# A change to a kernel

A Trainium2 kernel in Tile for eight cores. Each change is traced through the code before it is run; then its result is given, and at the end why.

## The inputs

From the reference program:

~~~python
kernel_name = 'mk_xattn_ffn_d2_seqx_r8_c8fb27'
~~~

The reference program's inputs, by name, type and shape, before any split over the cores:

~~~text
x: bfloat16 [64, 128, 128]
ctx_1024: bfloat16 [64, 120, 128]
L0_xattn_Wq: bfloat16 [128, 128]
L0_xattn_bq: bfloat16 [128]
L0_xattn_Wkv: bfloat16 [128, 256]
L0_xattn_bkv: bfloat16 [256]
L0_xattn_Wproj: bfloat16 [128, 128]
L0_xattn_bproj: bfloat16 [128]
L0_xattn_gq: bfloat16 [8]
L0_xattn_gk: bfloat16 [8]
L0_ffn_w1: bfloat16 [512, 128]
L0_ffn_conv_w: bfloat16 [512, 1, 3]
L0_ffn_conv_b: bfloat16 [512]
L0_ffn_w2: bfloat16 [128, 512]
L1_xattn_w1_w: bfloat16 [128, 128]
L1_xattn_w1_b: bfloat16 [128]
L1_xattn_w2_w: bfloat16 [128, 256]
L1_xattn_w2_b: bfloat16 [128]
L1_ffn_gate_w: bfloat16 [128, 8]
L1_ffn_Wg: bfloat16 [8, 128, 256]
L1_ffn_Wu: bfloat16 [8, 128, 256]
L1_ffn_Wd: bfloat16 [8, 256, 128]
~~~

## The kernel

This version passes the check below.

~~~python
import numpy as np
import concourse.bass as bass
import concourse.tile as tile
from concourse import mybir
ACT = mybir.ActivationFunctionType
ALU = mybir.AluOpType
AX = mybir.AxisListType
F32 = mybir.dt.float32
BF16 = mybir.dt.bfloat16
I32 = mybir.dt.int32
D = 128
SC = 120
BL = 8
NB = 4
NG = BL // NB
H = 16
HD = 8
HID = 512
E = 8
I2 = 256
MAGIC = 12582912.0
NPE = (4, 8)
SCORE_BOUND = 60.0
def input_shard_spec():
    sh = ("core_a", "core_b", "hbm")
    return {"x": (sh, None, None), "ctx_1024": (sh, None, None)}
def kernel(tc, ins, outs):
    nc = tc.nc
    out = outs[0]
    V, A, P, T = nc.vector, nc.scalar, nc.gpsimd, nc.tensor
    with (
        tc.sbuf_pool(name="const", bufs=1) as cp,
        tc.sbuf_pool(name="work0", bufs=2) as wp0,
        tc.sbuf_pool(name="work1", bufs=2) as wp1,
        tc.psum_pool(name="pmm0", bufs=2) as pmm0,
        tc.psum_pool(name="pmm1", bufs=2) as pmm1,
    ):
        wps, pmms = (wp0, wp1), (pmm0, pmm1)
        last = {}
        def after(inst, *names):
            for n in names:
                if n in last:
                    tc.add_manual_dep(inst.ins, last[n].ins.name, mybir.DependencyInfo(
                        mybir.DependencyClass.NoSync, mybir.DependencyReason.DATA), reason="table order")
            return inst
        def mm(g):
            return pmms[g].tile([128, 512], F32, name=f"mm{g}", tag="mm")
        def mmb(g):
            return pmms[g].tile([128, 1024], BF16, name=f"mmb{g}", tag="mm")
        def bc(ap, shape):
            return ap.broadcast_to(shape)
        nc.scalar.preload_act_table_set("natural_log_exp_and_others")
        ident = cp.tile([128, 128], BF16, name="ident")
        V.memset(ident[:], 1.0)
        P.affine_select(out=ident[:], in_=ident[:], compare_op=ALU.is_equal, fill=0.0,
                        base=0, pattern=[[-1, 128]], channel_multiplier=1)
        xin = cp.tile([128, BL, D], BF16, name="xin")
        xr = ins["x"].rearrange("b s d -> s b d")
        ctx = cp.tile([SC, BL, D], BF16, name="ctx")
        cr = ins["ctx_1024"].rearrange("b s d -> s b d")
        wkv = cp.tile([D, 2 * D], BF16, name="wkv")
        wq = cp.tile([D, D], BF16, name="wq")
        grow = cp.tile([1, 2, HD], BF16, name="grow")
        for i, nm in enumerate(("L0_xattn_gq", "L0_xattn_gk")):
            (nc.sync if i else nc.scalar).dma_start(out=grow[:, i, :], in_=ins[nm][:].unsqueeze(0))
        nc.sync.dma_start(out=xin[:, 0:NB, :], in_=xr[:, 0:NB, :])
        nc.scalar.dma_start(out=wkv[:], in_=ins["L0_xattn_Wkv"][:, :])
        nc.scalar.dma_start(out=ctx[:, 0:NB, :], in_=cr[:, 0:NB, :])
        nc.sync.dma_start(out=wq[:], in_=ins["L0_xattn_Wq"][:, :])
        brow = cp.tile([128, 5 * 512], BF16, name="brow")
        zrow = cp.tile([128, 512], BF16, name="zrow")
        V.memset(zrow[:], 0.0)
        V.memset(brow[:, 0:1536], 0.0)
        onesk = cp.tile([128, 128], BF16, name="onesk")
        V.memset(onesk[:], 0.0)
        V.memset(onesk[0:1, :], 1.0)
        V.memset(brow[:, 1536:2560], 0.0)
        def row(src, n, off, rep):
            nc.gpsimd.dma_start(
                out=brow[0:1, off:off + rep * n].rearrange("p (r n) -> p r n", r=rep),
                in_=src[:].unsqueeze(0).unsqueeze(0).broadcast_to([1, rep, n]),
            )
        row(ins["L0_xattn_bkv"], 256, 512, 2)
        row(ins["L0_xattn_bq"], 128, 0, 4)
        gqk = cp.tile([D, 2], BF16, name="gqk")
        for i, nm in enumerate(("L0_xattn_gq", "L0_xattn_gk")):
            nc.gpsimd.dma_start(
                out=gqk[:, i:i + 1],
                in_=ins[nm][:].unsqueeze(0).broadcast_to([H, HD]).unsqueeze(2),
            )
        hmask = cp.tile([128, 4], F32, name="hmask")
        msrc = np.zeros((128, 4), np.float32)
        for p in range(128):
            msrc[p, (p // HD) % 4] = 1.0
        nc.sync.dma_start(out=hmask[:], in_=nc.inline_tensor(msrc, name="hmask_src")[:, :])
        nc.sync.dma_start(out=xin[:, NB:, :], in_=xr[:, NB:, :])
        nc.scalar.dma_start(out=ctx[:, NB:, :], in_=cr[:, NB:, :])
        row(ins["L0_xattn_bproj"], 128, 1024, 4)
        row(ins["L0_ffn_conv_b"], 512, 1536, 1)
        row(ins["L1_xattn_w2_b"], 128, 2048, 4)
        bq4, bkv2, bproj4, convb, w2b4 = (brow[:, i * 512:(i + 1) * 512] for i in range(5))
        w1 = cp.tile([128, 4, D], BF16, name="w1")
        nc.sync.dma_start(out=w1[:], in_=ins["L0_ffn_w1"].rearrange("(c h) d -> h c d", h=128))
        wproj = cp.tile([D, D], BF16, name="wproj")
        nc.sync.dma_start(out=wproj[:], in_=ins["L0_xattn_Wproj"][:, :])
        w2 = cp.tile([128, HID], BF16, name="w2")
        nc.sync.dma_start(out=w2[:], in_=ins["L0_ffn_w2"][:, :])
        cw = cp.tile([128, 4, 3], BF16, name="cw")
        nc.sync.dma_start(out=cw[:], in_=ins["L0_ffn_conv_w"].rearrange("(c h) o k -> h c (o k)", h=128))
        l1w1 = cp.tile([D, D], BF16, name="l1w1")
        nc.sync.dma_start(out=l1w1[:], in_=ins["L1_xattn_w1_w"][:, :])
        l1b1 = cp.tile([D, 1], BF16, name="l1b1")
        nc.gpsimd.dma_start(out=l1b1[:], in_=ins["L1_xattn_w1_b"][:].unsqueeze(1))
        l1w2 = cp.tile([D, 2 * D], BF16, name="l1w2")
        nc.sync.dma_start(out=l1w2[:], in_=ins["L1_xattn_w2_w"][:, :])
        gw = cp.tile([D, E], BF16, name="gw")
        nc.sync.dma_start(out=gw[:], in_=ins["L1_ffn_gate_w"][:, :])
        selsrc = np.zeros((128, 4, 128), np.float32)
        for t in range(128):
            for k in range(2):
                selsrc[t, (t % 2) * 2 + k, 64 * k + t // 2] = 1.0
        sel32 = cp.tile([128, 4, 128], F32, name="sel32")
        nc.sync.dma_start(out=sel32[:], in_=nc.inline_tensor(selsrc.reshape(128, 512), name="sel_src")[:, :]
                          .rearrange("p (a b) -> p a b", a=4))
        wg = cp.tile([D, E, I2], BF16, name="wg")
        nc.sync.dma_start(out=wg[:], in_=ins["L1_ffn_Wg"].rearrange("e d i -> d e i"))
        wu = cp.tile([D, E, I2], BF16, name="wu")
        nc.sync.dma_start(out=wu[:], in_=ins["L1_ffn_Wu"].rearrange("e d i -> d e i"))
        wd = cp.tile([128, E, 2, D], BF16, name="wd")
        nc.sync.dma_start(out=wd[:], in_=ins["L1_ffn_Wd"].rearrange("e (c i) d -> i e c d", i=128))
        onesf = cp.tile([128, 128], F32, name="onesf")
        P.memset(onesf[:], 1.0)
        gvec = cp.tile([D, 1], F32, name="gvec")
        P.tensor_scalar(gvec[:], gqk[:, 0:1], float(1.0 / np.sqrt(HD)), None, op0=ALU.mult)
        P.tensor_tensor(out=gvec[:], in0=gvec[:], in1=gqk[:, 1:2], op=ALU.mult)
        vaug = cp.tile([SC, BL, H, HD + 1], BF16, name="vaug")
        P.memset(vaug[:, :, :, HD:HD + 1], 1.0)
        xqT = cp.tile([128, BL, 130], BF16, name="xqT")
        P.memset(xqT[:, :, 0:130:129], 0.0)
        sel = cp.tile([128, 4, 128], BF16, name="sel")
        esel = cp.tile([128, E, 128], BF16, name="esel")
        P.memset(esel[:], 1.0)
        P.affine_select(out=esel[:], in_=esel[:], compare_op=ALU.is_equal, fill=0.0,
                        base=0, pattern=[[-1, E], [0, 128]], channel_multiplier=1)
        gprod = cp.tile([1, HD], F32, name="gprod")
        V.scalar_tensor_tensor(out=gprod[:], in0=grow[:, 0, :], scalar=float(np.sqrt(HD)), in1=grow[:, 1, :],
                               op0=ALU.mult, op1=ALU.mult)
        bound = cp.tile([1, 1], F32, name="bound")
        V.tensor_reduce(out=bound[:], in_=gprod[:], axis=AX.X, op=ALU.max, apply_absolute_value=True)
        warm = mm(1)
        for _ in range(9):
            T.matmul(warm[:], lhsT=zrow[:, 0:128], rhs=zrow[:], start=True, stop=True)
        bound_reg = nc.values_load(bound[:].bitcast(I32))
        mhalf = cp.tile([128, NB], F32, name="mhalf")
        P.memset(mhalf[:], -0.5)
        magic = cp.tile([128, 1], F32, name="magic")
        V.memset(magic[:], MAGIC)
        epsc = cp.tile([128, 2], F32, name="epsc")
        V.memset(epsc[:, 0:1], 1e-5)
        V.memset(epsc[:, 1:2], 1e-6)
        def rsqrt_act(g, dst, src, ei, scale, n):
            p = dst.shape[0]
            t = wps[g].tile([128, 64], F32, name="rs_l", bufs=2)[:p, 0:n]
            A.activation(out=t, in_=src, func=ACT.Ln, bias=epsc[:p, ei:ei + 1], scale=scale)
            return A.activation(out=dst, in_=t, func=ACT.Exp, scale=-0.5)
        def ln_stats(g, xs, act=False):
            st = wps[g].tile([128, NB, 6], F32, name="ln_st")
            mv = wps[g].tile([128, NB, 2], F32, name="ln_mv")
            rstd = wps[g].tile([128, NB], F32, name="ln_rstd")
            for b in range(NB):
                V.bn_stats(out=st[:, b, :], in_=xs[:, b, :])
            for b in range(NB):
                V.bn_aggr(out=mv[:, b, :], in_=st[:, b, :])
            if act:
                rsqrt_act(g, rstd[:], mv[:, :, 1], 0, 1.0, NB)
            else:
                P.tensor_scalar(rstd[:], mv[:, :, 1], 1e-5, None, op0=ALU.add)
                P.tensor_tensor(out=rstd[:], in0=rstd[:], in1=mhalf[:], op=ALU.pow)
            return mv, rstd
        def ln_transposed(g, xs, name, first=False):
            mv, rstd = ln_stats(g, xs, first)
            xn = wps[g].tile([128, NB, D], BF16, name="xn", bufs=1)
            for b in range(NB):
                (P if b == NB - 1 and not first else V).tensor_scalar(xn[:, b, :], xs[:, b, :], mv[:, b, 0:1], rstd[:, b:b + 1],
                                                        op0=ALU.subtract, op1=ALU.mult)
            xnT = wps[g].tile([128, NB * 128], BF16, name=name, bufs=1)
            ps = mmb(g)
            for b in range(NB):
                T.transpose(ps[:, b * 128:(b + 1) * 128], xn[:, b, :], ident[:])
            cpy = (V.tensor_copy if first and g else A.copy)(out=xnT[:], in_=ps[:, 0:NB * 128])
            if first and g == 0:
                last["xnT"] = cpy
            return xnT
        ctxT = cp.tile([128, BL, SC], BF16, name="ctxT")
        KT = cp.tile([128, BL, SC], BF16, name="KT")
        kk = cp.tile([128, BL, SC], BF16, name="kk")
        cb = cp.tile([128, BL, SC], BF16, name="cb")
        P.memset(cb[:], 0.0)
        gTs = [cp.tile([128, NB * 128], BF16, name=f"gT{g}") for g in range(NG)]
        for gt in gTs:
            P.memset(gt[:], 0.0)
        cv = cp.tile([SC, BL, D], BF16, name="cv")
        def fl(t, g):
            return t[:, g * NB:(g + 1) * NB, :].rearrange("p b s -> p (b s)")
        def context(g):
            bs = range(g * NB, (g + 1) * NB)
            if g == 0:
                pt = psc[0].tile([128, 2, 1024], BF16, name="pt", tag="sc")
                pkk = psc[0].tile([128, 2, 512], F32, name="pkk", tag="sc")
            ps = pt[:, 0] if g == 0 else mmb(g)
            for i, b in enumerate(bs):
                T.transpose(ps[:, i * SC:(i + 1) * SC], ctx[:, b, :], ident[:SC, :SC])
            last["ctxT"] = A.copy(out=fl(ctxT, g), in_=ps[:, 0:NB * SC])
            khat = wps[g].tile([SC, NB, D], BF16, name="khat", bufs=1)
            ss = wps[g].tile([SC, NB * H], F32, name="kss")
            rk = wps[g].tile([SC, NB * H], F32, name="krk")
            pks = []
            for i0 in range(0, NB, 2):
                pk = pkk[:, i0 // 2] if g == 0 else mm(g)
                T.matmul(pk[:SC, :], lhsT=onesk[:, :SC], rhs=bkv2, start=True, stop=False, skip_group_check=True)
                for i in range(2):
                    T.matmul(pk[:SC, i * 256:(i + 1) * 256], lhsT=ctxT[:, g * NB + i0 + i, :], rhs=wkv[:],
                             start=False, stop=True, skip_group_check=True)
                pkv = pk[:SC, :].rearrange("p (b t h d) -> p b t h d", b=2, t=2, h=H)
                pks.append(pkv)
                sq = wps[g].tile([SC, 2, H, HD], F32, name="ksq")
                A.activation(out=sq[:], in_=pkv[:, :, 0], func=ACT.Square)
                A.copy(out=vaug[:, g * NB + i0:g * NB + i0 + 2, :, 0:HD], in_=pkv[:, :, 1])
                V.tensor_reduce(out=ss[:, i0 * H:(i0 + 2) * H], in_=sq[:].rearrange("p b h d -> p (b h) d"),
                                axis=AX.X, op=ALU.add)
            last["krk"] = rsqrt_act(g, rk[:], ss[:], 1, 1.0 / HD, NB * H)
            for i in range(NB):
                V.tensor_tensor(
                    out=khat[:, i, :].rearrange("p (h d) -> p h d", h=H),
                    in0=pks[i // 2][:, i % 2, 0],
                    in1=bc(rk[:, i * H:(i + 1) * H].unsqueeze(2), [SC, H, HD]), op=ALU.mult)
            ps = pt[:, 1] if g == 0 else mmb(g)
            for i, b in enumerate(bs):
                T.transpose(ps[:, i * SC:(i + 1) * SC], khat[:, i, :], ident[:SC, :SC])
            V.tensor_scalar(fl(KT, g), ps[:, 0:NB * SC], gvec[:, 0:1], None, op0=ALU.mult)
        inv_sqrt_d = float(1.0 / np.sqrt(D))
        def context_l1(g, l1w2T):
            bs = range(g * NB, (g + 1) * NB)
            cT = fl(ctxT, g)
            ps = mm(g)
            T.matmul(ps[:, 0:NB * SC], lhsT=l1w1[:], rhs=cT, start=True, stop=True)
            A.activation(out=fl(kk, g), in_=ps[:, 0:NB * SC], func=ACT.Copy, scale=inv_sqrt_d)
            ps = mm(g)
            T.matmul(ps[0:1, 0:NB * SC], lhsT=l1b1[:], rhs=cT, start=True, stop=True)
            A.activation(out=fl(cb, g)[0:1], in_=ps[0:1, 0:NB * SC], func=ACT.Copy, scale=inv_sqrt_d)
            ps = mm(g)
            for i, b in enumerate(bs):
                T.matmul(ps[:SC, i * 128:(i + 1) * 128], lhsT=ctxT[:, b, :], rhs=l1w2T[:, 1, :], start=True, stop=True)
            A.copy(out=fl(cv, g), in_=ps[:SC, 0:512])
        def prep_scales():
            def absmean(w, n, name):
                rs = cp.tile([128, 1], F32, name=name + "_rs")
                junk = wps[1].tile([128, 512], BF16, name="junk", bufs=1)
                after(A.activation(out=junk[:], in_=w, func=ACT.Abs, accum_out=rs[:]), "xnT" if name == "wm1" else "krk")
                ps = psc[0].tile([128, 2, 512], F32, name="wsum", tag="sc")
                T.matmul(ps[:, 0, 0:1], lhsT=onesf[:], rhs=rs[:], start=True, stop=True)
                m = cp.tile([128, 2], F32, name=name + "_m")
                V.tensor_scalar(m[:, 0:1], ps[:, 0, 0:1], 1.0 / n, 1e-5, op0=ALU.mult, op1=ALU.max)
                V.reciprocal(out=m[:, 1:2], in_=m[:, 0:1])
                return m
            w1f = w1[:].rearrange("p c d -> p (c d)")
            wm1 = absmean(w1f, HID * D, "wm1")
            wm2 = absmean(w2[:], HID * D, "wm2")
            return wm1, wm2
        def prep_ternary(wm1, wm2):
            def ternary(eng, w, m, name):
                t = cp.tile([128, 512], F32, name=name + "t")
                i = cp.tile([128, 512], BF16, name=name + "i")
                eng.tensor_scalar(t[:], w, m[:, 1:2], MAGIC, op0=ALU.mult, op1=ALU.add)
                eng.tensor_scalar(t[:], t[:], MAGIC + 1.0, MAGIC - 1.0, op0=ALU.min, op1=ALU.max)
                eng.tensor_scalar(i[:], t[:], MAGIC, None, op0=ALU.subtract)
                return i
            w1f = w1[:].rearrange("p c d -> p (c d)")
            w1i = ternary(V, w1f, wm1, "w1")
            w1j = cp.tile([128, 3, 512], BF16, name="w1j")
            for j in range(3):
                V.tensor_tensor(out=w1j[:, j, :].rearrange("p (c d) -> p c d", c=4), in0=w1i[:].rearrange("p (c d) -> p c d", c=4),
                                in1=bc(cw[:, :, j:j + 1], [128, 4, 128]), op=ALU.mult)
            w2i = ternary(P, w2[:], wm2, "w2")
            return wm1, wm2, w1j, w2i
        def prep_ffn(wm1, wm2, w1j, w2i):
            w1c = cp.tile([128, 3, 512], BF16, name="w1c")
            w2T = cp.tile([128, 4, 128], BF16, name="w2T")
            for src, dst in ((w1j[:, 0, :], w1c[:, 0, :]), (w1j[:, 1, :], w1c[:, 1, :]), (w1j[:, 2, :], w1c[:, 2, :]),
                             (w2i[:], w2T[:].rearrange("p c d -> p (c d)"))):
                ps = mmb(0)
                for c in range(4):
                    T.transpose(ps[:, c * 128:(c + 1) * 128], src[:, c * 128:(c + 1) * 128], ident[:])
                V.tensor_copy(out=dst, in_=ps[:, 0:512])
            return wm1, wm2, w1c, w2T
        def prep_l1():
            g = 1
            l1w2T = cp.tile([128, 2, 128], BF16, name="l1w2T")
            ps = mmb(g)
            for c in range(2):
                T.transpose(ps[:, c * 128:(c + 1) * 128], l1w2[:, c * 128:(c + 1) * 128], ident[:])
            A.copy(out=l1w2T[:].rearrange("p c d -> p (c d)"), in_=ps[:, 0:256])
            P.tensor_copy(out=sel[:], in_=sel32[:])
            return l1w2T
        def l0_q(g, x0):
            pq = mm(g)
            T.matmul(pq[:], lhsT=onesk[:], rhs=bq4, start=True, stop=False, skip_group_check=True)
            xnT = ln_transposed(g, x0, "xnT", True)
            for b in range(NB):
                T.matmul(pq[:, b * 128:(b + 1) * 128], lhsT=xnT[:, b * 128:(b + 1) * 128], rhs=wq[:],
                         start=False, stop=True, skip_group_check=True)
            sq = wps[g].tile([128, NB * 128], F32, name="qsq", bufs=1)
            A.activation(out=sq[:], in_=pq[:], func=ACT.Square)
            ss = wps[g].tile([128, NB * H], F32, name="qss")
            V.tensor_reduce(out=ss[:], in_=sq[:].rearrange("p (n d) -> p n d", d=HD), axis=AX.X, op=ALU.add)
            rq = wps[g].tile([128, NB * H], F32, name="qrq")
            rsqrt_act(g, rq[:], ss[:], 1, 1.0 / HD, NB * H)
            qhat = wps[g].tile([128, NB, D], BF16, name="qhat", bufs=1)
            V.tensor_tensor(
                out=qhat[:].rearrange("p b (h d) -> p (b h) d", h=H),
                in0=pq[:].rearrange("p (n d) -> p n d", d=HD),
                in1=bc(rq[:].unsqueeze(2), [128, NB * H, HD]), op=ALU.mult)
            ps = mmb(g)
            for b in range(NB):
                T.transpose(ps[:, b * 128:(b + 1) * 128], qhat[:, b, :], ident[:])
            qm = wps[g].tile([128, NB, 4, 128], BF16, name="qm", bufs=1)
            pv = ps[:, 0:512].rearrange("p (b s) -> p b s", b=NB)
            for j in range(4):
                if j % 2 and g == 0:
                    A.activation(out=qm[:, :, j, :], in_=pv, func=ACT.Copy, scale=hmask[:, j:j + 1])
                else:
                    V.tensor_scalar(qm[:, :, j, :], pv, hmask[:, j:j + 1], None, op0=ALU.mult)
            return qm
        selm = cp.tile([128, H, SC], BF16, name="selm")
        def prep_selm():
            P.memset(selm[:], 1.0)
            for r in range(0, 128, 32):
                P.affine_select(out=selm[r:r + 32], in_=selm[r:r + 32], compare_op=ALU.is_equal, fill=0.0,
                                base=0, pattern=[[-1, H], [0, SC]], channel_multiplier=1)
        def row_max(g, b, gb, qm):
            nmx = wps[g].tile([128, 4, 32], BF16, name="nmx", bufs=1)
            V.memset(nmx[:], 0.0)
            for r in range(4):
                ps = mm(g)
                for j in range(4):
                    T.matmul(ps[:, j * SC:(j + 1) * SC], lhsT=qm[r * 32:r * 32 + 32, b, j, :],
                             rhs=KT[r * 32:r * 32 + 32, gb, :], start=True, stop=True)
                V.tensor_reduce(out=nmx[:, 0, r * 4:r * 4 + 4], in_=ps[:, 0:4 * SC].rearrange("p (j s) -> p j s", j=4),
                                axis=AX.X, op=ALU.max, negate=True)
            V.tensor_copy(out=nmx[:, 1:4, :], in_=bc(nmx[:, 0:1, :], [128, 3, 32]))
            ps = mmb(g)
            T.transpose(ps[:, 0:128], nmx[:].rearrange("p r k -> p (r k)"), ident[:])
            mT = wps[g].tile([128, 128], BF16, name="mT", bufs=1)
            V.tensor_copy(out=mT[:], in_=ps[:, 0:128])
            return mT
        def l0_attn(g, qm, x0, x1, bounded):
            for b0 in range(0, NB, 2):
                po = mm(g)
                for bi in range(2):
                    b = b0 + bi
                    gb = g * NB + b
                    pT = wps[g].tile([SC, H, 128], BF16, name="pT", tag="big")
                    if not bounded:
                        mT = row_max(g, b, gb, qm)
                    for ih in range(2):
                        sc = psc[0].tile([128, 2, 512], F32, name="sc", tag="sc")
                        for i in range(2):
                            r = (ih * 2 + i) * 32
                            T.matmul(sc[:SC, i, :], lhsT=KT[r:r + 32, gb, :],
                                     rhs=qm[r:r + 32, b].rearrange("p j s -> p (j s)"), start=True, stop=bounded,
                                     skip_group_check=not bounded)
                            if not bounded:
                                for j in range(4):
                                    T.matmul(sc[:SC, i, j * 128:(j + 1) * 128], lhsT=selm[r:r + 32, r // 8 + j, :],
                                             rhs=mT[r:r + 32, :], start=False, stop=(j == 3), skip_group_check=True)
                        last["exp0"] = A.activation(out=pT[:, ih * 8:(ih + 1) * 8, :].rearrange("p h s -> p (h s)"),
                                                    in_=sc[:SC].rearrange("p i n -> p (i n)"), func=ACT.Exp)
                    for h in range(H):
                        o = bi * 144 + h * 9
                        T.matmul(po[:, o:o + 9], lhsT=pT[:, h, :], rhs=vaug[:, gb, h, :], start=True, stop=True)
                pov = po[:, 0:288].rearrange("p (n e) -> p n e", e=9)
                rd = wps[g].tile([128, 2 * H], F32, name="rd")
                V.reciprocal(out=rd[:], in_=pov[:, :, 8])
                o_sb = wps[g].tile([128, 2, D], BF16, name="o_sb")
                V.tensor_tensor(out=o_sb[:].rearrange("p b (h d) -> p (b h) d", h=H), in0=pov[:, :, 0:8],
                                in1=bc(rd[:].unsqueeze(2), [128, 2 * H, HD]), op=ALU.mult)
                pt = mmb(g)
                for bi in range(2):
                    T.transpose(pt[:, bi * 128:(bi + 1) * 128], o_sb[:, bi, :], ident[:])
                oT = wps[g].tile([128, 256], BF16, name="oT")
                V.tensor_copy(out=oT[:], in_=pt[:, 0:256])
                pp = mm(g)
                T.matmul(pp[:, 0:256], lhsT=onesk[:], rhs=bproj4[:, 0:256], start=True, stop=False, skip_group_check=True)
                for bi in range(2):
                    T.matmul(pp[:, bi * 128:(bi + 1) * 128], lhsT=oT[:, bi * 128:(bi + 1) * 128], rhs=wproj[:],
                             start=False, stop=True, skip_group_check=True)
                V.tensor_tensor(out=x1[:, b0:b0 + 2, :].rearrange("p b d -> p (b d)"), in0=pp[:, 0:256],
                                in1=x0[:, b0:b0 + 2, :].rearrange("p b d -> p (b d)"), op=ALU.add)
        def l0_ffn_up(g, x1, wm1, wm2, w1c, w2T):
            mv, rstd = ln_stats(g, x1)
            c = wps[g].tile([128, NB, D], F32, name="xc", bufs=1)
            for b in range(NB):
                if g == 0:
                    V.tensor_scalar(c[:, b, :], x1[:, b, :], mv[:, b, 0:1], -1.0, op0=ALU.subtract, op1=ALU.mult)
                else:
                    A.activation(out=c[:, b, :], in_=x1[:, b, :], func=ACT.Identity, bias=mv[:, b, 0:1], scale=-1.0)
            am = wps[g].tile([128, NB], F32, name="am")
            V.tensor_reduce(out=am[:], in_=c[:], axis=AX.X, op=ALU.max, apply_absolute_value=True)
            V.tensor_tensor(out=am[:], in0=am[:], in1=rstd[:], op=ALU.mult)
            V.tensor_scalar(am[:], am[:], 1e-5, -1.0 / 127.0, op0=ALU.max, op1=ALU.mult)
            qs = wps[g].tile([128, NB, 2], F32, name="qs")
            V.reciprocal(out=qs[:, :, 0], in_=am[:])
            V.tensor_tensor(out=qs[:, :, 0], in0=qs[:, :, 0], in1=rstd[:], op=ALU.mult)
            V.tensor_scalar(qs[:, :, 1], am[:], wm1[:, 0:1], -1.0, op0=ALU.mult, op1=ALU.mult)
            V.tensor_tensor(out=c[:], in0=c[:], in1=bc(qs[:, :, 0:1], [128, NB, D]), op=ALU.mult)
            V.tensor_scalar(c[:], c[:], 127.0, MAGIC, op0=ALU.min, op1=ALU.add)
            xq = wps[g].tile([128, NB, D], BF16, name="xq", bufs=1)
            for b in range(NB):
                V.tensor_scalar(xq[:, b, :], c[:, b, :], MAGIC, qs[:, b, 1:2], op0=ALU.subtract, op1=ALU.mult)
            ps = mmb(g)
            for b in range(NB):
                T.transpose(ps[:, b * 128:(b + 1) * 128], xq[:, b, :], ident[:])
            (V.tensor_copy if g == 0 else A.copy)(out=xqT[:, g * NB:(g + 1) * NB, 1:129], in_=ps[:, 0:512].rearrange("p (b s) -> p b s", b=NB))
            hss = []
            for b0 in range(0, NB, 2):
                hs = wps[g].tile([128, 2, HID], F32, name="hs", tag="big")
                ph = psc[0].tile([128, 2, 512], F32, name="ph", tag="sc")
                for bi in range(2):
                    gb = g * NB + b0 + bi
                    T.matmul(ph[:, bi, :], lhsT=onesk[:], rhs=convb, start=True, stop=False)
                    for j in range(3):
                        T.matmul(ph[:, bi, :], lhsT=xqT[:, gb, j:j + 128], rhs=w1c[:, j, :], start=False, stop=(j == 2))
                    last["silu0"] = after(A.activation(out=hs[:, bi, :], in_=ph[:, bi, :], func=ACT.Silu), "exp0")
                hss.append(hs)
            return hss
        def l0_ffn_down(g, x1, x2, hss, wm1, wm2, w1c, w2T):
            for b0 in range(0, NB, 2):
                hs = hss[b0 // 2]
                a2 = wps[g].tile([128, 2, 3], F32, name="a2")
                V.tensor_reduce(out=a2[:, :, 0], in_=hs[:], axis=AX.X, op=ALU.max, apply_absolute_value=True)
                V.tensor_scalar(a2[:, :, 0], a2[:, :, 0], 1e-5, 1.0 / 127.0, op0=ALU.max, op1=ALU.mult)
                V.reciprocal(out=a2[:, :, 1], in_=a2[:, :, 0])
                V.tensor_scalar(a2[:, :, 2], a2[:, :, 0], wm2[:, 0:1], None, op0=ALU.mult)
                for bi in range(2):
                    b = b0 + bi
                    A.activation(out=hs[:, bi, :], in_=hs[:, bi, :], func=ACT.Identity, bias=magic[:, 0:1],
                                 scale=a2[:, bi, 1:2])
                    hq = wps[g].tile([128, HID], BF16, name="hq")
                    V.tensor_scalar(hq[:], hs[:, bi, :], MAGIC, 127.0, op0=ALU.subtract, op1=ALU.min)
                    ps = mmb(g)
                    for cc in range(4):
                        T.transpose(ps[:, cc * 128:(cc + 1) * 128], hq[:, cc * 128:(cc + 1) * 128], ident[:])
                    hqT = wps[g].tile([128, 4, 128], BF16, name="hqT")
                    A.copy(out=hqT[:].rearrange("p c s -> p (c s)"), in_=ps[:, 0:512])
                    py = mm(g)
                    for cc in range(4):
                        T.matmul(py[:, 0:128], lhsT=hqT[:, cc, :], rhs=w2T[:, cc, :], start=(cc == 0), stop=(cc == 3))
                    V.scalar_tensor_tensor(out=x2[:, b, :], in0=py[:, 0:128], scalar=a2[:, bi, 2:3], in1=x1[:, b, :],
                                           op0=ALU.mult, op1=ALU.add)
        def l1_attn(g, x2, x3, l1w2T):
            xnT = ln_transposed(g, x2, "xnT")
            ps = mm(g)
            for b in range(NB):
                gb = g * NB + b
                T.matmul(ps[:, b * SC:(b + 1) * SC], lhsT=xnT[:, b * 128:(b + 1) * 128], rhs=kk[:, gb, :],
                         start=True, stop=False)
                T.matmul(ps[:, b * SC:(b + 1) * SC], lhsT=onesk[:], rhs=cb[:, gb, :], start=False, stop=True)
            sv = ps[:, 0:NB * SC].rearrange("p (b s) -> p b s", b=NB)
            nm = wps[g].tile([128, NB], F32, name="nm")
            V.tensor_reduce(out=nm[:], in_=sv, axis=AX.X, op=ALU.max, negate=True)
            pr = wps[g].tile([128, NB, SC], BF16, name="pr", bufs=1)
            sm = wps[g].tile([128, NB], F32, name="sm")
            for b in range(NB):
                last[f"exp1_{g}"] = after(
                    A.activation(out=pr[:, b, :], in_=sv[:, b, :], func=ACT.Exp, bias=nm[:, b:b + 1],
                                 accum_out=sm[:, b:b + 1]), "silu0")
            V.reciprocal(out=sm[:], in_=sm[:])
            prn = wps[g].tile([128, NB, SC], BF16, name="prn", bufs=1)
            for b in range(NB):
                V.tensor_scalar(prn[:, b, :], pr[:, b, :], sm[:, b:b + 1], None, op0=ALU.mult)
            ps = mmb(g)
            for b in range(NB):
                T.transpose(ps[:SC, b * 128:(b + 1) * 128], prn[:, b, :], ident[:])
            prT = wps[g].tile([SC, NB * 128], BF16, name="prT", bufs=1)
            A.copy(out=prT[:], in_=ps[:SC, 0:512])
            po = mm(g)
            T.matmul(po[:], lhsT=onesk[:], rhs=w2b4, start=True, stop=False, skip_group_check=True)
            for b in range(NB):
                gb = g * NB + b
                sl_ = slice(b * 128, (b + 1) * 128)
                T.matmul(po[:, sl_], lhsT=xnT[:, sl_], rhs=l1w2T[:, 0, :], start=False, stop=False, skip_group_check=True)
                T.matmul(po[:, sl_], lhsT=prT[:, sl_], rhs=cv[:, gb, :], start=False, stop=True, skip_group_check=True)
            V.tensor_tensor(out=x3[:].rearrange("p b d -> p (b d)"), in0=po[:],
                            in1=x2[:].rearrange("p b d -> p (b d)"), op=ALU.add)
        def moe_pre(g, x3):
            xnT = ln_transposed(g, x3, "xnTm")
            pl = mm(g)
            for b in range(NB):
                T.matmul(pl[:, b * E:(b + 1) * E], lhsT=xnT[:, b * 128:(b + 1) * 128], rhs=gw[:], start=True, stop=True)
            lv = pl[:, 0:NB * E].rearrange("p (b e) -> p b e", b=NB)
            mx = wps[g].tile([128, NB], F32, name="mx")
            V.tensor_reduce(out=mx[:], in_=lv, axis=AX.X, op=ALU.max)
            ex = wps[g].tile([128, NB, E], F32, name="ex")
            V.tensor_tensor(out=ex[:], in0=lv, in1=bc(mx[:].unsqueeze(2), [128, NB, E]), op=ALU.subtract)
            A.activation(out=ex[:], in_=ex[:], func=ACT.Tanh, scale=0.5)
            rx = wps[g].tile([128, NB, E], F32, name="rx")
            V.tensor_scalar(rx[:], ex[:], -1.0, 1.0, op0=ALU.mult, op1=ALU.add)
            V.reciprocal(out=rx[:], in_=rx[:])
            V.scalar_tensor_tensor(out=ex[:], in0=ex[:], scalar=1.0, in1=rx[:], op0=ALU.add, op1=ALU.mult)
            V.tensor_reduce(out=mx[:], in_=ex[:], axis=AX.X, op=ALU.add)
            V.reciprocal(out=mx[:], in_=mx[:])
            gt = wps[g].tile([128, NB, E], BF16, name="gt")
            V.tensor_tensor(out=gt[:], in0=ex[:], in1=bc(mx[:].unsqueeze(2), [128, NB, E]), op=ALU.mult)
            ps = mmb(g)
            for b in range(NB):
                T.transpose(ps[:E, b * 128:(b + 1) * 128], gt[:, b, :], ident[:])
            gT = gTs[g]
            V.tensor_copy(out=gT[0:E, :], in_=ps[:E, 0:512])
            return xnT, gT
        gdram = nc.dram_tensor("gate_rows", [NG, E, NB * 128], BF16)
        gbc = cp.tile([128, E, NB * 128], BF16, name="gbc")
        def moe_gated(g, pgu, xnT, gT):
            xg = cp.tile([128, E, NB * 128], BF16, name=f"xg{g}")
            npe = NPE[g]
            if npe < E:
                nc.sync.dma_start(out=gdram[g, npe:E, :], in_=gT[npe:E, :])
            for e in range(npe, E, 2):
                nc.sync.dma_start(out=gbc[:, e:e + 2, :], in_=gdram[g, e:e + 2, :].partition_broadcast(128))
            for e in range(E):
                if e >= npe:
                    (P if e % 2 else V).tensor_tensor(out=xg[:, e, :], in0=gbc[:, e, :], in1=xnT[:], op=ALU.mult)
                    continue
                ps = pgu.tile([128, 512], F32, name="gbp", tag="gu") if g == 0 else mm(g)
                T.matmul(ps[:], lhsT=esel[:, e, :], rhs=gT[:], start=True, stop=True)
                if e % 2 == 0:
                    V.tensor_tensor(out=xg[:, e, :], in0=ps[:], in1=xnT[:], op=ALU.mult)
                else:
                    gb = wps[g].tile([128, 512], BF16, name="gb")
                    A.copy(out=gb[:], in_=ps[:])
                    P.tensor_tensor(out=xg[:, e, :], in0=gb[:], in1=xnT[:], op=ALU.mult)
            return xnT, xg
        def moe(g, pgu, xnT, xg, x3, y_out):
            py = mm(g)
            for q in range(2):
                for j in range(2):
                    o = (q * 2 + j) * 128
                    for k in range(2):
                        T.matmul(py[:, o:o + 128], lhsT=sel[:, j * 2 + k, :], rhs=x3[:, q * 2 + k, :],
                                 start=(o == 0 and k == 0), stop=False, skip_group_check=True)
            for e in range(E):
                for c in range(2):
                    if g == 1 and (e * 2 + c) % 3 == 2:
                        pg, pu = mm(0)[:], mm(0)[:]
                    else:
                        pg, pu = (pgu.tile([128, 512], F32, name="gu", tag="gu")[:] for _ in range(2))
                    T.matmul(pg, lhsT=wg[:, e, c * 128:(c + 1) * 128], rhs=xnT[:], start=True, stop=True)
                    T.matmul(pu, lhsT=wu[:, e, c * 128:(c + 1) * 128], rhs=xg[:, e, :], start=True, stop=True)
                    s = wps[g].tile([128, 512], BF16, name="s", bufs=3)
                    after(A.activation(out=s[:], in_=pg, func=ACT.Silu), "exp1_1")
                    hh = wps[g].tile([128, 512], BF16, name="hh", bufs=3)
                    if (e * 2 + c) % 4 == 3:
                        ub = wps[g].tile([128, 512], BF16, name="gb")
                        A.copy(out=ub[:], in_=pu)
                        P.tensor_tensor(out=hh[:], in0=ub[:], in1=s[:], op=ALU.mult)
                    else:
                        V.tensor_tensor(out=hh[:], in0=pu, in1=s[:], op=ALU.mult)
                    for q in range(2):
                        for j in range(2):
                            o = (q * 2 + j) * 128
                            T.matmul(py[:, o:o + 128], lhsT=hh[:, q * 256 + j:(q + 1) * 256:2], rhs=wd[:, e, c, :],
                                     start=False, stop=(e == E - 1 and c == 1), skip_group_check=True)
            V.tensor_copy(out=y_out, in_=py[:])
        def moe_pair(g, q, pgu, xnT, xg, x3, y_out):
            ts = slice(q * 256, (q + 1) * 256)
            py = mm(g)
            for j in range(2):
                for k in range(2):
                    T.matmul(py[:, j * 128:(j + 1) * 128], lhsT=sel[:, j * 2 + k, :], rhs=x3[:, q * 2 + k, :],
                             start=(j == 0 and k == 0), stop=False, skip_group_check=True)
            for e in range(E):
                for c in range(2):
                    if (e * 2 + c) % 3 == 2:
                        gu = mm(0)
                    else:
                        gu = pgu.tile([128, 512], F32, name="gu", tag="gu")
                    ws = slice(c * 128, (c + 1) * 128)
                    T.matmul(gu[:, 0:256], lhsT=wg[:, e, ws], rhs=xnT[:, ts], start=True, stop=False, skip_group_check=True)
                    T.matmul(gu[:, 256:512], lhsT=wu[:, e, ws], rhs=xg[:, e, ts], start=False, stop=True, skip_group_check=True)
                    s = wps[g].tile([128, 256], BF16, name="sh", bufs=4)
                    after(A.activation(out=s[:], in_=gu[:, 0:256], func=ACT.Silu), "exp1_1")
                    hh = wps[g].tile([128, 256], BF16, name="hhh", bufs=4)
                    V.tensor_tensor(out=hh[:], in0=gu[:, 256:512], in1=s[:], op=ALU.mult)
                    for j in range(2):
                        T.matmul(py[:, j * 128:(j + 1) * 128], lhsT=hh[:, j:256:2], rhs=wd[:, e, c, :],
                                 start=False, stop=(e == E - 1 and c == 1), skip_group_check=True)
            V.tensor_copy(out=y_out, in_=py[:, 0:256])
        x1 = cp.tile([128, BL, D], F32, name="x1")
        x2 = cp.tile([128, BL, D], F32, name="x2")
        x3 = cp.tile([128, BL, D], BF16, name="x3")
        def sl(t, g):
            return t[:, g * NB:(g + 1) * NB, :]
        psc = [None]
        def forward(bounded):
            with tc.block(schedule_with_timeline_sim=True):
                with tc.psum_pool(name="psc", bufs=2) as psc[0]:
                    last.clear()
                    if not bounded:
                        prep_selm()
                    qms = [l0_q(0, sl(xin, 0))]
                    context(0)
                    wsc = prep_scales()
                    context(1)
                    qms.append(l0_q(1, sl(xin, 1)))
                    wsc = prep_ternary(*wsc)
                    l0_attn(0, qms[0], sl(xin, 0), sl(x1, 0), bounded)
                    l0_attn(1, qms[1], sl(xin, 1), sl(x1, 1), bounded)
                    ffnw = prep_ffn(*wsc)
                    hss = l0_ffn_up(0, sl(x1, 0), *ffnw)
                    l1w2T = prep_l1()
                    context_l1(0, l1w2T)
                    l0_ffn_down(0, sl(x1, 0), sl(x2, 0), hss, *ffnw)
                    hss = l0_ffn_up(1, sl(x1, 1), *ffnw)
                with tc.psum_pool(name="pgu", bufs=4, reuse_waits="tile") as pgu:
                    l1_attn(0, sl(x2, 0), sl(x3, 0), l1w2T)
                    l0_ffn_down(1, sl(x1, 1), sl(x2, 1), hss, *ffnw)
                    context_l1(1, l1w2T)
                    g0 = moe_pre(0, sl(x3, 0))
                    l1_attn(1, sl(x2, 1), sl(x3, 1), l1w2T)
                    pre = [moe_gated(0, pgu, *g0)]
                    g1 = moe_pre(1, sl(x3, 1))
                    pre.append(moe_gated(1, pgu, *g1))
                    ov = out.rearrange("(r g q) s d -> g r (q s) d", r=8, g=NG, q=4).rearrange("g r (q p j) d -> g r p q (j d)", q=2, j=2)
                    for g, q in ((0, None), (1, 0), (1, 1)):
                        w = NB * 128 if q is None else 256
                        yo = cp.tile([128, w], BF16, name=f"yo{g}{q}")
                        if q is None:
                            moe(g, pgu, *pre[g], sl(x3, g), yo[:])
                        else:
                            moe_pair(g, q, pgu, *pre[g], sl(x3, g), yo[:])
                        ev = cp.tile([128, 8, w], BF16, name=f"ev{g}{q}")
                        with tc.collective(replica_groups=[list(range(8))], shared_outs=[ev[:]], sems=1) as cc:
                            (recv,) = cc.sems
                            inc = cc.remote_dma_broadcast_einops(ev[:], yo[:], remote_sem=recv, repeat="R p f -> S p R f")
                            cc.wait_inc(recv, inc, acquire=[ev[:]])
                        if q is None:
                            for r in range(8):
                                nc.sync.dma_start(out=ov[g, r], in_=ev[:, r, :].rearrange("p (q n) -> p q n", q=2))
                        else:
                            for r in range(0, 8, 2):
                                eng = nc.sync if r % 4 == 0 or q == 0 else nc.scalar
                                eng.dma_start(out=ov[g, r:r + 2, :, q, :].rearrange("r p n -> p r n"), in_=ev[:, r:r + 2, :])
        with tc.If(bound_reg < int(np.float32(SCORE_BOUND).view(np.int32))) as small:
            forward(True)
        with small.Else():
            forward(False)
~~~

## The check

Each version is built for the chip and then run in the instruction-level simulator with its race detector on. The run must end, and the outputs must be finite and agree with the reference within bounds. A version can fail by a data race, a semaphore race, a deadlock, NaN or inf, wrong values, a read of memory that it has not written, or a refusal by the build. The simulator fills memory that was never written with NaN and refuses most reads of bytes that still belong to an earlier tile. Tile gives a tile its slot at its first write; tiles of one tag take their slots in the order in which the code first writes them, while other ready work may be reordered; a deadlock over slots is found when the kernel is built. The race detector takes semaphore waits and drains, with what follows from them, as order. Queue order serves between TensorE's matmuls and transposes, except in the row-tile case below; on another engine it does not order a compute instruction's write after an earlier compute instruction's read, whatever the distance. It also counts as data races, when nothing orders them, two engines on one PSUM bank and 32-partition quadrant, reads included; two matmuls from different row tiles of one tiling mode into one bank and quadrant; and two Pool instructions in which different Q7 cores both read or both write the same 16 partitions, the cores being counted from each operand's start partition. A wait on an engine's compute instruction covers its earlier compute instructions. Most reads of SBUF or PSUM bytes last written under another tensor's name are refused, padding included.

## Change 1, to the kernel above

~~~diff
--- before.py
+++ after.py
@@ -43,6 +43,9 @@
                     tc.add_manual_dep(inst.ins, last[n].ins.name, mybir.DependencyInfo(
                         mybir.DependencyClass.NoSync, mybir.DependencyReason.DATA), reason="table order")
             return inst
+        def load_table(func, *names):
+            with tc.high_priority():
+                return after(A.activation(out=warm[:], in_=magic[:], func=func, scale=0.0), *names)
         def mm(g):
             return pmms[g].tile([128, 512], F32, name=f"mm{g}", tag="mm")
         def mmb(g):
@@ -155,6 +158,7 @@
         P.memset(mhalf[:], -0.5)
         magic = cp.tile([128, 1], F32, name="magic")
         V.memset(magic[:], MAGIC)
+        warm = cp.tile([128, 1], F32, name="warm")
         epsc = cp.tile([128, 2], F32, name="epsc")
         V.memset(epsc[:, 0:1], 1e-5)
         V.memset(epsc[:, 1:2], 1e-6)
@@ -614,18 +618,21 @@
                     wsc = prep_ternary(*wsc)
                     l0_attn(0, qms[0], sl(xin, 0), sl(x1, 0), bounded)
                     l0_attn(1, qms[1], sl(xin, 1), sl(x1, 1), bounded)
+                    load_table(ACT.Silu, "exp0")
                     ffnw = prep_ffn(*wsc)
                     hss = l0_ffn_up(0, sl(x1, 0), *ffnw)
                     l1w2T = prep_l1()
                     context_l1(0, l1w2T)
                     l0_ffn_down(0, sl(x1, 0), sl(x2, 0), hss, *ffnw)
                     hss = l0_ffn_up(1, sl(x1, 1), *ffnw)
+                    load_table(ACT.Exp, "silu0")
                 with tc.psum_pool(name="pgu", bufs=4, reuse_waits="tile") as pgu:
                     l1_attn(0, sl(x2, 0), sl(x3, 0), l1w2T)
                     l0_ffn_down(1, sl(x1, 1), sl(x2, 1), hss, *ffnw)
                     context_l1(1, l1w2T)
                     g0 = moe_pre(0, sl(x3, 0))
                     l1_attn(1, sl(x2, 1), sl(x3, 1), l1w2T)
+                    load_table(ACT.Silu, "exp1_1")
                     pre = [moe_gated(0, pgu, *g0)]
                     g1 = moe_pre(1, sl(x3, 1))
                     pre.append(moe_gated(1, pgu, *g1))
~~~

### Trace

1. The diff in order.
- Hunk 1 adds `load_table(func, *names)`: one ScalarE activation from `magic[:]` to `warm[:]`, with `scale=0.0`, under `tc.high_priority()`, with edges from `after`.
- Hunk 2 adds `warm = cp.tile([128, 1], F32, name="warm")`, SBUF, pool `const`, own tag.
- Hunk 3 adds three calls in `forward`: Silu after `exp0`, Exp after `silu0`, Silu after `exp1_1`. No semaphore, index or PSUM tag is named.

2. The name `warm` already exists: `warm = mm(1)` is a PSUM tile written by nine matmuls. Could the helper write that PSUM bank instead? Python binds the closure cell late. The `mm(1)` binding is used only in the warm-up loop, the new assignment comes afterwards, and `forward` first runs at the bottom inside `tc.If`. At each call `warm` is therefore the SBUF tile. The old PSUM tile keeps its one use, its tag `mm` in `pmms[1]` and its place in the slot rotation.

3. Operands. `magic` is [128,1] fp32, filled by `V.memset(magic[:], MAGIC)` before the If. Input and output both have 128 partitions, lie in SBUF and are fp32. ScalarE computes func(scale * in + bias) and takes an immediate scale, as the Trainium skill's ScalarE page states. With bias left at its default, as in the kernel's other Silu calls, x' = 0 * 12582912 = 0. Silu(0) = 0 and Exp(0) = 1, so all three results are finite.

4. Is unwritten memory read? `magic` is complete over 128 rows by its memset, and Tile records that write against the new read. `warm` is never an input anywhere in the printed code, so its values 0, 1, 0 reach no output.

5. Hazards on `warm`. The first write takes the slot; the second and third are ScalarE writes over the same 128 x 4 bytes. Tile tracks WAW on the tile and issues the waits it needs. The manual edges add order as well: call 1 follows the last Exp of `l0_attn(1)`, call 2 follows the last Silu of `l0_ffn_up(1)`, and call 3 follows the last Exp of `l1_attn(1)`. `magic` is only read after its memset, so no later writer meets these reads.

6. Are the dictionary keys present? `last.clear()` runs at the start of each `forward`. `exp0` is set in both `l0_attn` calls before call 1; `silu0` is set in `l0_ffn_up` before call 2; `exp1_{g}` with g = 1 is set in `l1_attn(1)` before call 3. Even a missing key would be skipped by `if n in last`.

7. Can the edges form a cycle? Each edge points from a new activation to an instruction traced earlier. Nothing stores the helper's return value in `last`, so no later instruction gains a manual edge to it. Raised priority can only pull it up to the point where its predecessor has been issued. Taking the Silu of call 1: its predecessor is the final Exp on the same engine, so queue position suffices for a NoSync edge. No tile slot is awaited except `warm`'s own, which within one branch is taken once.

8. The two branches. `forward(True)` and `forward(False)` are both traced, and both write the one `warm` object, allocated outside. `x1` and `x2` are likewise allocated outside and written in both. Here there is only a single tile, so no second tile of that tag waits for a release.

9. Activation tables. Does the extra Silu or Exp leave a wrong set active for a neighbour? After call 1 come Identity or Copy and Silu. After call 2 come `l1_attn`'s Exp and copies. After call 3, `moe_pre(1)` runs Tanh while group 1's gating follows. A function absent from the active set would give garbage, but the Trainium skill's ScalarE page says a load is placed before every activation that needs one. A misplaced preload costs only time.

10. Space. `warm` takes 4 bytes, padded to 32 per partition. Summing the printed tiles gives about 120096 for `const`, 46528 for `work0` and 51648 for `work1`: 218272 bytes. That exceeds 208 KiB (212992) already before the change, so the builder evidently does not apply that figure to this sum; against the active 229376 some 11104 remain, and 32 bytes fit.

11. `tc.high_priority()` is not defined in the printed lines; its use as a context manager cannot be checked further here.

12. Weighing: no step met a fault. The riskiest new access is the repeated write of `warm` under raised priority, closed by Tile's tracking. The forecast is a pass.

Verdict before the run: it passes the check (chance of passing: 90 in 100).

### Result

The version passed the check.

## Why change 1 passed

A near version produced NaN or inf:

~~~text
concourse.bass_interp.WorkerFailure: Worker process crashed during simulation: 1 (exit code 1), 2 (exit code 1), 3 (exit code 1), 4 (exit code 1), 5 (exit code 1), 6 (exit code 1), 7 (exit code 1), 8 (exit code 1)
Worker 1 raised bass_rust.NonfiniteError: dt.float32@magic_204_set:[[1, 128], [1, 1]]_acted has 128 nonfinite elements, 100%
(The other workers' errors are in this exception's `raised`, and on stderr.)
~~~

From that version to this one:

~~~diff
--- before.py
+++ after.py
@@ -46,5 +46,5 @@
         def load_table(func, *names):
             with tc.high_priority():
-                return after(A.activation(out=warm[:], in_=magic[:], func=func), *names)
+                return after(A.activation(out=warm[:], in_=magic[:], func=func, scale=0.0), *names)
         def mm(g):
             return pmms[g].tile([128, 512], F32, name=f"mm{g}", tag="mm")
~~~

`load_table` exists only to run one activation early, and its input is borrowed: `magic`, filled by `V.memset(magic[:], MAGIC)` with 12582912.0. The place where this could most easily break is the second call, `load_table(ACT.Exp, "silu0")`, because exp of 12582912 is far beyond fp32 range.

The line that keeps it right is `func=func, scale=0.0`. The Trainium skill states that an ACTIVATE computes `func(scale * in + bias)`. With the bias at its default, as in the kernel's other Silu calls, the argument becomes 0, so Silu gives 0 and Exp gives 1.

The near version had the same call without `scale=0.0`. Its message names `magic_204_set`, `_acted`, with 128 nonfinite elements, 100%: every partition of a [128, 1] activation of `magic`. The message does not name the function; likely it is the Exp call, since Silu(12582912) stays finite in fp32.

The deciding rule comes from the skill's formula and from the message, which shows that the simulator refuses a nonfinite activation result. No printed line reads `warm`, so that inf would likely have reached no output; whether it would do harm on a chip is not run.

The trace in hindsight. The forecast was right. Step 3 decided it: argument 0, results 0 and 1, all finite. Step 12 named the repeated write of `warm` as riskiest; the near run shows the argument of Exp was the tighter spot.

Step 10 is false: "51648 for `work1`" and "218272 bytes. That exceeds 208 KiB". Tags `s` and `hh` are used only in `moe`, which is called only for g = 0, so `work1` holds 45504. The total is 120096 + 46528 + 45504 = 212128, which is about 700 under about 208 KiB (about 212,800), and 32 more bytes fit. The inference that the builder ignores that figure falls with it.

The pass settles step 11's doubt about `tc.high_priority()`.

To carry over. When an activation is added only to load a table early, put the borrowed input's real value through `func(scale * in + bias)` for every function passed in: a result that nothing reads is still checked for inf.
